# A change to a kernel

A Trainium2 kernel in raw Bass. Each change is traced through the code before it is run; then its result is given, and at the end why.

## The inputs

The reference program's inputs, by name, type and shape:

~~~text
x: float32 [4, 1024, 512]
cond_1024: float32 [4, 512]
L1_cond_Wx: float32 [512, 2048]
L1_cond_Wh: float32 [512, 2048]
L1_cond_b: float32 [2048]
L2_cond_W_f: float32 [512, 512]
L2_cond_b_f: float32 [512]
L2_cond_W_i: float32 [512, 512]
L2_cond_b_i: float32 [512]
L2_cond_W_h: float32 [512, 512]
L2_cond_b_h: float32 [512]
L3_cond_Wx: float32 [512, 2048]
L3_cond_Wh: float32 [512, 2048]
L3_cond_b: float32 [2048]
~~~

## The kernel

This version passes the check below. Parts that the changes do not touch are left out, as marked.

~~~python
import concourse.bass as bass
from concourse import mybir
from contextlib import ExitStack
F32 = mybir.dt.float32
F16 = mybir.dt.float16
BF16 = mybir.dt.bfloat16
I32 = mybir.dt.int32
ALU = mybir.AluOpType
ACT = mybir.ActivationFunctionType
AX = mybir.AxisListType
B, T, D = 4, 1024, 512
P = 128
NC = D // P
Q = 32
NJ = P // Q
G4 = 4 * D
NG = 4 * NC
TB = T // P
U = 8
UB = U * B
ROUNDS = T // U
XCOLS = T * B
V = 4
VB = V * B
BETWEEN = 3
SUMS = NC * B
PREP = 6
XTAIL = 2 * UB
NF = NC // 2
AHEAD = V
AB = P
# ... lines 32 to 38 stand in the diff
H_SCALE = 2.0 ** 7
W_TOP = 2.0 ** 13
BIG = 3.0e38
class Sems:
    def __init__(self, nc, ctx, prefix, names):
        self.h = {n: ctx.enter_context(nc.semaphore(prefix + n)) for n in names.split()}
    def __getitem__(self, n):
        return self.h[n]
def in_chip_order():
    at = 0
    for chunk, gate, n in RUNS:
        yield at, slice(gate, gate + n), slice(chunk, chunk + NF)
        at += n * NF
def load_weight(dst, src, sp, sem, chunks=range(NC)):
    v = src.rearrange("(k p) (g m) -> p k g m", p=P, g=4)
    for k in chunks:
        for at, gates, units in in_chip_order():
# ... lines 56 to 58 left out
def load_and_sparsify(nc, m, x, cond, lstm_loads, small):
    with ExitStack() as ctx:
        s = Sems(nc, ctx, "a_", "x0 x1 cond weights id0 tp cpv cps one absd recs recl expd thd zs cum le "
                                "hot gat gate2 msk upd recp small")
        tp = [ctx.enter_context(nc.psum_tensor(f"tp{i}", [P, 512], F32)) for i in range(8)]
        PART = 4
# ... lines 65 to 74 left out
        def xt(n):
            b, c = divmod(n, NC)
            return m.xa[:, c, 0:XCOLS].rearrange("p (t b) -> p b t", b=B)[:, b, :]
        @block.sync
        def _(sp):
            for k in range(B * TB // PART):
                if k >= 2:
                    sp.wait_ge(s["tp"], PART * (k - 1))
                b, half = divmod(k, TB // PART)
                sp.dma_start(ring[:, (k % 2) * PART:(k % 2 + 1) * PART, :],
                             x[b, half * PART * P:(half + 1) * PART * P, :].rearrange("(n p) d -> p n d", p=P)).then_inc(s[f"x{k % 2}"], 16)
                if k == 1:
                    with nc.allow_non_contiguous_dma(reason="small vectors, features to partitions"):
                        for c in range(NC):
                            sp.dma_start(m.cond[:, c, :], cond[:, c * P:(c + 1) * P].rearrange("b p -> p b")).then_inc(s["cond"], 16)
# ... lines 90 to 97 left out
        def _(pool):
# ... lines 99 to 104 left out
            for i in range(2, n_tiles + 3):
# ... lines 106 to 111 left out
                if i >= 3:
                    n = i - 3
                    pool.wait_ge(s["msk"], n + 1)
                    nc.gpsimd.tensor_tensor(xt(n), xt(n), gm[:, n % 2, :], ALU.mult).then_inc(s["upd"], 1)
        @block.tensor
        def _(pe):
            pe.wait_ge(s["id0"], 2)
            for n in range(B * TB):
# ... lines 120 to 124 left out
                for c in range(NC):
                    last = nc.tensor.transpose(tp[n % 8][:, c * P:(c + 1) * P], ring[:, n % (2 * PART), c * P:(c + 1) * P], m.ident[:])
                last.then_inc(s["tp"], 1)
        def out_of(n):
            b, tb = divmod(n, TB)
# ... lines 130 to 132 left out
        def _(act):
# ... lines 134 to 148 left out
            for i in range(n_tiles + 2):
                b, c = divmod(i, NC)
# ... lines 151 to 162 left out
        def _(dve):
# ... lines 164 to 167 left out
            def reciprocal(n):
                dve.wait_ge(s["absd"], n + 1)
                nc.vector.reciprocal(col(1, n), col(0, n)).then_inc(s["recl"], 1)
                dve.wait_ge(s["recl"], n + 1)
                nc.vector.tensor_scalar(col(2, n), col(1, n), 2.0, None, ALU.mult).then_inc(s["recs"], 1)
            def reciprocal_pi(n):
                dve.wait_ge(s["expd"], n + 1)
                nc.vector.reciprocal(col(4, n), col(3, n)).then_inc(s["recp"], 1)
            def cumulate(n):
                b, c = divmod(n, NC)
                dve.wait_ge(s["thd"], n + 1)
                nc.vector.tensor_tensor_scan(pi[n % 2], running, pi[n % 2], 0.0, ALU.mult, ALU.add).then_inc(s["cum"], 1)
# ... lines 180 to 182 left out
                nc.vector.tensor_scalar(mk[:, n % 2, 1:T + 1], pi[n % 2], 0.001, m.cond[:, c, b:b + 1], ALU.add, ALU.is_le).then_inc(s["le"], 1)
            def mask(n):
                dve.wait_ge(s["hot"], n + 1)
                nc.vector.tensor_tensor_reduce(out=dd[n % 2], in0=dd[n % 2], in1=ax[n % 4], scale=1.0, scalar=0.0, op0=ALU.mult,
                                               op1=ALU.add, accum_out=col(5, n)).then_inc(s["gat"], 1)
                dve.wait_ge(s["gat"], n + 1)
                nc.vector.scalar_tensor_tensor(col(6, n), mk[:, n % 2, T:T + 1], BIG, col(5, n), ALU.mult, ALU.add).then_inc(s["gate2"], 1)
# ... lines 190 to 192 left out
                nc.vector.tensor_scalar(gm[:, n % 2, :], ax[n % 4], col(6, n), 1.0, ALU.is_ge, ALU.add).then_inc(s["msk"], 1)
            dve.wait_ge(s["cond"], 16 * NC)
            for i in range(n_tiles + 3):
                b, c = divmod(i, NC)
                if c == 0 and b < B:
                    for n in range(b * TB, (b + 1) * TB, 2):
                        dve.wait_ge(s["tp"], n + 1)
                        dst, src = out_of(n)
                        nc.vector.tensor_copy(dst, src).then_inc(s["cpv"], 1)
                if i < n_tiles:
                    reciprocal(i)
                if 2 <= i < n_tiles + 2:
                    cumulate(i - 2)
                if 1 <= i <= n_tiles:
                    reciprocal_pi(i - 1)
                if i >= 3:
                    mask(i - 3)
def lstm(nc, m, tag, x_all, weights, wh, b, wh_there, front=None):
    with ExitStack() as ctx:
        s = Sems(nc, ctx, tag, "bias biasd biasp exponent usual sxb xh xscaled xhi xw sq root prep zero br0 ones amaxk amax amaxall cond dbl hi lo "
# ... lines 213 to 219 stand in the diff
        H = sbt("H", [P, V, NC, Q], F16)
        HH = sbt("HH", [P, 2, V, NC * B])
        XC = sbt("XC", [P, NC, VB])
        SXB = sbt("SXB", [P, NC, VB])
        XH = sbt("XH", [P, 2, NC, Q], F16)
        ONES = sbt("ONES", [P, Q], BF16)
        BR = sbt("BR", [P, NJ, NG * Q], BF16)
        BF = sbt("BF", [NJ, NG * Q])
        BP = sbt("BP", [NJ, 3, NG * Q], BF16)
        GT = sbt("GT", [P, NG, Q])
        CS = sbt("CS", [P, NC, B])
        one_sig = sbt("one_sig", [P, 1])
        low, one_less, em = sbt("low", [P, 1]), sbt("one_less", [P, 1]), sbt("em", [P, 1])
        amaxk = sbt("amaxk", [P, 2 * NC])
        sums = sbt("sums", [P, SUMS])
        amax, amaxall = sbt("amax", [P, 2]), sbt("amaxall", [P, 2])
        usual_i = sbt("usual_i", [P, 1], I32)
        root, e2, rcp, rcpm, sc, sch, sx, common, inv, half_inv = (
            sbt(n, [P, 1]) for n in ("root", "e2", "rcp", "rcpm", "sc", "sch", "sx", "common", "inv", "half_inv"))
        class Half:
            def __init__(self, name, chunk):
                at = 0 if chunk == 0 else GA
                self.ks = range(chunk, chunk + NF)
                self.chunks = slice(chunk, chunk + NF)
                self.cols = slice(chunk * B, (chunk + NF) * B)
                self.banks = [pst(f"P{name}{i}") for i in range(2)]
                self.at, self.gif, self.o = at, (at, at + 3 * NF), (at + 3 * NF, at + 4 * NF)
                pre, state = pst("PRE" + name), sbt("GB" + name, [P, 6 * M])
                self.pre_gif, self.pre_o = (pre[:, 0:3 * M], None) if chunk == 0 else (pre[:, M:4 * M], None)
                self.pre = pre
                blocks = state[:].rearrange("p (n m) -> p n m", m=M)
                self.tanhs = state[:].rearrange("p (n two m) -> p n two m", two=2, m=M)[:, :, 0, :]
                self.i_f, self.g_c, self.c = self.tanhs[:, 1:3, :], blocks[:, 0:2, :], blocks[:, 1, :]
                self.products = sbt("PR" + name, [P, 2, M])[:]
                self.tanh_c = tanhs_c[:, chunk * B:(chunk + NF) * B]
                self.sig_o = sbt("SIGO" + name, [P, M])
        tanhs_c = pst("TC")
        first, second = Half("A", 0), Half("B", NF)
# ... lines 258 to 264 stand in the diff
        second.pre_o = first.pre[:, 3 * M:4 * M]
        wx_sb, stage, w16, wx16, junk = weights
        xt = x_all[:, 0:NC * XCOLS].rearrange("p (c n) -> p c n", c=NC)
        xt_ahead = x_all[:, 2 * VB:2 * VB + NC * XCOLS].rearrange("p (c n) -> p c n", c=NC)
        block = ctx.enter_context(nc.Block())
        tile_cols = lambda w, k, j, lo, hi: w[:, k, :].rearrange("p (gc j i) -> p gc j i", j=NJ, i=Q)[:, lo:hi, j, :]
        by_unit = lambda a: a.rearrange("p (c b) -> p c b", b=B)
        g_cols = lambda w, k: w[:, k, :].rearrange("p (h n) -> p h n", h=2)[:, :, 0:NF * P]
        parts = lambda a: a.rearrange("p c (u s b) -> p c u s b", s=2, b=B)
        def all_rounds(eng, a_round):
            if not front:
                with eng.Fori(0, ROUNDS) as r:
                    a_round(r)
                return
            with eng.Fori(0, AHEAD) as r:
                a_round(r)
            with eng.Fori(1, ROUNDS // RPB) as block:
                with eng.Fori(0, RPB) as c:
                    a_round(eng.snap(block * RPB + c), c, block)
# ... lines 284 to 288 left out
        def _(sp):
            if front:
                for dst, src in front.loads:
                    sp.dma_start(dst, src).then_inc(s["next"], 16)
            for k in range(wh_there, NC):
                load_weight(stage, wh, sp, s[f"wh{k}"], [k])
            with nc.allow_non_contiguous_dma(reason="the bias in the order of the column tiles"):
                v = b.rearrange("(g c j i) -> j g c i", g=4, j=NJ, i=Q)
                for at, gates, units in in_chip_order():
                    for g in range(gates.start, gates.stop):
                        here = (at + (g - gates.start) * NF) * Q
                        sp.dma_start(BF[:, here:here + NF * Q].rearrange("p (c i) -> p c i", c=NF),
                                     v[:, g, units, :]).then_inc(s["bias"], 16)
            sp.wait_ge(s["br0"], 1)
            for part in range(3):
                sp.wait_ge(s["biasd"], 3 + 2 * part - (part == 2))
                for j in range(NJ):
# ... lines 306 to 312 stand in the diff
                        sp.wait_ge(s["stored"], 16 * (1 + RPB * EARLY))
# ... lines 314 to 319 stand in the diff
            def parts_of_x(x, buf, n):
                by_step = lambda a: a.rearrange("p c (u b) -> p c u b", b=B)
                hi, lo = parts(XH[:, buf])[:, :, :, 0, :], parts(XH[:, buf])[:, :, :, 1, :]
                nc.gpsimd.tensor_tensor(XC[:], x, SXB[:], ALU.mult).then_inc(s["xscaled"], 1)
                nc.gpsimd.tensor_tensor(hi, by_step(x), by_step(SXB[:]), ALU.mult).then_inc(s["xhi"], 1)
                pool.wait_ge(s["xscaled"], n)
                pool.wait_ge(s["xhi"], n)
                nc.gpsimd.tensor_tensor(lo, by_step(XC[:]), hi, ALU.subtract).then_inc(s["xh"], 1)
# ... lines 328 to 334 stand in the diff
            for k in range(NC):
                pool.wait_ge(s["amaxk"], k + 1)
                nc.gpsimd.tensor_scalar(g_cols(stage, k), g_cols(stage, k), 2.0, None, ALU.mult).then_inc(s["dbl"], 1)
            for k in range(NC):
                pool.wait_ge(s["amaxk"], NC + k + 1)
                nc.gpsimd.tensor_scalar(g_cols(wx_sb, k), g_cols(wx_sb, k), 2.0, None, ALU.mult).then_inc(s["dbl"], 1)
            pool.wait_ge(s["amax"], 2)
            nc.gpsimd.partition_all_reduce(amaxall[:], amax[:], P, bass.bass_isa.ReduceOp.max).then_inc(s["amaxall"], 1)
            pool.wait_ge(s["sxb"], 2)
            for n in range(2):
# ... lines 345 to 355 stand in the diff
                    pool.wait_ge(s["xh"], pool.snap(r * 2 + (v + 2)))
                    parts_of_x(xt_ahead[:, :, bass.ds(r * UB + v * VB, VB)], v, pool.snap(r * 2 + (v + 3)))
                    ready = pool.snap(r * U + (v * V + V + 1))
                    pool.wait_ge(s["h_a"], ready)
# ... lines 360 to 377 stand in the diff
            half_cols = lambda half: slice(half.at * Q, (half.at + GA) * Q)
            def bias_product(half, buf):
                for j in range(NJ):
                    nc.tensor.matmul(half.banks[buf][Q * j:Q * (j + 1), 0:GA * Q], ONES[:], BR[:, j, half_cols(half)],
                                     start=True, stop=False, skip_group_check=True)
            def x_product(half, buf, k, part):
                for j in range(NJ):
                    last = nc.tensor.matmul(half.banks[buf][Q * j:Q * (j + 1), 0:GA * Q], XH[:, buf, k, :],
                                            wx16[:, k, part, j, half_cols(half)], start=False, stop=False, skip_group_check=True)
                return last
            def h_product(half, buf, u, k, part):
                rows = 2 * B * (u + 1)
                for j in range(NJ):
                    last = nc.tensor.matmul(half.banks[buf][Q * j:Q * j + rows, 0:GA * Q], H[:, u, k, 0:rows],
                                            w16[:, part, k, j, half_cols(half)], start=False,
                                            stop=(k == NC - 1 and part == 1), skip_group_check=True)
                return last
            x_order = [(half, k, part) for half in (first, second) for k in range(NC) for part in range(2)]
            of_first = [(k, part) for k in first.ks for part in range(2)]
            of_second = [(k, part) for k in second.ks for part in range(2)]
            in_between, rest = of_first[:BETWEEN], of_first[BETWEEN:]
            def turn(n):
                w, k = divmod(n, NC)
                if n >= len(turned):
                    pe.wait_ge(s["cw"], n - len(turned) + 1)
                for h in range(NC):
                    last = nc.tensor.transpose(turned[n % len(turned)][:, h * P:(h + 1) * P],
                                               front.natural[:, w * NC + h, k * P:(k + 1) * P], m.ident[:])
                last.then_inc(s["tw"], 1)
            if front:
                pe.wait_ge(s["next"], 16 * len(front.loads))
# ... lines 409 to 416 left out
            pe.wait_ge(s["cond"], 1)
            for k in range(NC):
                for half in (first, second):
                    for j in range(NJ):
                        last = nc.tensor.matmul(half.banks[0][Q * j:Q * j + B, 0:GA * Q], CS[:, k, :],
                                                tile_cols(stage, k, j, half.at, half.at + GA),
                                                start=False, stop=False, skip_group_check=True)
                last.then_inc(s["cond"], 1)
            pe.wait_ge(s["hi"], 2 * NC)
            pe.wait_ge(s["lo"], 2 * NC)
            pe.wait_ge(s["xh"], 1)
            for half, k, part in x_order:
                last = x_product(half, 0, k, part)
            last.then_inc(s["xw"], 1)
            if front:
                for n in range(len(turned), 3 * NC):
                    turn(n)
                pe.wait_ge(s["cw"], 3 * NC)
            def a_round(r, c=None, block=None):
                for v in range(2):
                    for u in range(V):
                        now = pe.snap(r * U + (v * V + u + 1))
                        pe.wait_ge(s["h_a"], now)
                        for k, part in of_first:
                            h_product(first, v, u, k, part)
                        for k, part in in_between:
                            h_product(second, v, u, k, part)
                        pe.wait_ge(s["h_b"], now)
                        for k, part in of_second:
                            last = h_product(first, v, u, k, part)
                        last.then_inc(s["gates_a"], 1)
                        for k, part in rest + of_second:
                            last = h_product(second, v, u, k, part)
                        last.then_inc(s["gates_b"], 1)
                        if u == 0:
                            pe.wait_ge(s["xh"], pe.snap(r * 2 + (v + 2)))
                            bias_product(first, 1 - v)
                            bias_product(second, 1 - v)
                        for half, k, part in x_order[4 * u:4 * u + 4]:
# ... lines 456 to 470 stand in the diff
        def _(act):
            for n in range(SUMS):
                piece = slice(n * T, (n + 1) * T)
                if n >= 8:
                    act.wait_ge(s["sq"], n - 7)
                nc.scalar.activation(junk[:, n % 8, :], x_all[:, piece], ACT.Square, accum_out=sums[:, n:n + 1]).then_inc(s["sq"], 1)
            act.wait_ge(s["amaxall"], 1)
            nc.scalar.activation(root[:], amaxall[:, 1:2], ACT.Sqrt).then_inc(s["root"], 1)
            act.wait_ge(s["prep"], PREP)
            act.wait_ge(s["sq"], SUMS)
            wh_arrived(act)
            for k in range(NC):
                act.wait_ge(s["dbl"], k + 1)
                for j in range(NJ):
                    last = nc.scalar.activation(w16[:, 0, k, j, :].rearrange("p (gc i) -> p gc i", i=Q),
                                                tile_cols(stage, k, j, 0, NG), ACT.Copy, scale=sch[:])
                last.then_inc(s["hi"], 1)
            for k in range(NC):
                act.wait_ge(s["dbl"], NC + k + 1)
                act.wait_ge(s["lo"], k + 1)
                act.wait_ge(s["cond"], k + 2)
                for j in range(NJ):
                    last = nc.scalar.activation(wx16[:, k, 0, j, :].rearrange("p (gc i) -> p gc i", i=Q),
                                                tile_cols(wx_sb, k, j, 0, NG), ACT.Copy, scale=sc[:])
                last.then_inc(s["hi"], 1)
            if front:
                for n in range(3 * NC):
                    w, k = divmod(n, NC)
                    act.wait_ge(s["tw"], NC * (w + 1))
# ... lines 500 to 505 stand in the diff
                        act.wait_ge(s["pre_a"], now)
                        nc.scalar.activation(first.tanhs, first.pre_gif.rearrange("p (n m) -> p n m", n=3), ACT.Tanh,
                                             scale=half_scale).then_inc(s["g_a"], 1)
                        act.wait_ge(s["pre_b"], now)
                        nc.scalar.activation(first.sig_o[:], first.pre_o, ACT.Sigmoid, scale=scale)
                        act.wait_ge(s["c_a"], now)
                        nc.scalar.activation(first.tanh_c, first.c, ACT.Tanh, scale=0.5).then_inc(s["tc_a"], 1)
                        nc.scalar.activation(second.tanhs, second.pre_gif.rearrange("p (n m) -> p n m", n=3), ACT.Tanh,
                                             scale=half_scale).then_inc(s["g_b"], 1)
                        act.wait_ge(s["preo_b"], now)
                        nc.scalar.activation(second.sig_o[:], second.pre_o, ACT.Sigmoid, scale=scale)
                        act.wait_ge(s["c_b"], now)
# ... lines 518 to 526 stand in the diff
            with act.If(usual != 0):
                steps(1.0 / (W_TOP * H_SCALE), 0.5 / (W_TOP * H_SCALE))
            with act.Else():
                steps(inv[:], half_inv[:])
        @block.vector
        def _(dve):
            nc.vector.memset(first.c, 0.0).then_inc(s["zero"], 1)
            nc.vector.memset(second.c, 0.0).then_inc(s["zero"], 1)
            nc.vector.memset(H[:], 0.0).then_inc(s["zero"], 1)
            nc.vector.memset(SXB[:], 1.0).then_inc(s["sxb"], 1)
            for k in range(NC):
                wh_arrived(dve, [k])
                nc.vector.tensor_reduce(amaxk[:, k:k + 1], stage[:, k, :], AX.X, ALU.max, apply_absolute_value=True).then_inc(s["amaxk"], 1)
            for k in range(NC):
                nc.vector.tensor_reduce(amaxk[:, NC + k:NC + k + 1], wx_sb[:, k, :], AX.X, ALU.max, apply_absolute_value=True).then_inc(s["amaxk"], 1)
            dve.wait_ge(s["amaxk"], 2 * NC)
            nc.vector.tensor_reduce(amax[:, 0:1], amaxk[:], AX.X, ALU.max, apply_absolute_value=True).then_inc(s["amax"], 1)
            dve.wait_ge(s["sq"], SUMS)
            nc.vector.tensor_reduce(amax[:, 1:2], sums[:], AX.X, ALU.max, apply_absolute_value=True).then_inc(s["amax"], 1)
            dve.wait_ge(s["bias"], 16 * 8)
            g_bias = BF[:].rearrange("p (h n) -> p h n", h=2)[:, :, 0:NF * Q]
            nc.vector.tensor_scalar(g_bias, g_bias, 2.0, None, ALU.mult).then_inc(s["biasd"], 1)
# ... lines 549 to 555 left out
            nc.vector.scalar_tensor_tensor(low[:], e2[:], USUAL[1], low[:], ALU.is_le, ALU.mult).then_inc(s["exponent"], 1)
            nc.vector.tensor_scalar(one_less[:], e2[:], -1.0, 1.0, ALU.mult, ALU.add).then_inc(s["exponent"], 1)
            dve.wait_ge(s["exponent"], 5)
            nc.vector.scalar_tensor_tensor(e2[:], one_less[:], low[:], e2[:], ALU.mult, ALU.add).then_inc(s["exponent"], 1)
# ... lines 560 to 564 left out
            nc.vector.scalar_tensor_tensor(low[:], em[:], H_SCALE, low[:], ALU.is_le, ALU.mult).then_inc(s["exponent"], 1)
            nc.vector.reciprocal(rcp[:], e2[:]).then_inc(s["exponent"], 1)
            nc.vector.reciprocal(rcpm[:], em[:]).then_inc(s["exponent"], 1)
            dve.wait_ge(s["exponent"], 11)
            nc.vector.tensor_copy(usual_i[:], low[:]).then_inc(s["usual"], 1)
            nc.vector.tensor_scalar(sc[:], rcp[:], W_TOP, None, ALU.mult).then_inc(s["prep"], 1)
            nc.vector.tensor_scalar(sx[:], rcpm[:], H_SCALE * H_SCALE, None, ALU.mult).then_inc(s["prep"], 1)
            nc.vector.tensor_scalar(sch[:], rcpm[:], rcp[:], W_TOP * H_SCALE, ALU.mult, ALU.mult).then_inc(s["prep"], 1)
            nc.vector.tensor_scalar(common[:], rcpm[:], rcp[:], W_TOP * H_SCALE * H_SCALE, ALU.mult, ALU.mult).then_inc(s["prep"], 1)
            nc.vector.tensor_scalar(inv[:], em[:], e2[:], 1.0 / (W_TOP * H_SCALE * H_SCALE), ALU.mult, ALU.mult).then_inc(s["prep"], 1)
            nc.vector.tensor_scalar(half_inv[:], em[:], e2[:], 0.5 / (W_TOP * H_SCALE * H_SCALE), ALU.mult, ALU.mult).then_inc(s["prep"], 1)
            dve.wait_ge(s["prep"], PREP)
            nc.vector.tensor_scalar(CS[:].rearrange("p c b -> p (c b)"), m.cond[:].rearrange("p c b -> p (c b)"), common[:], None,
                                    ALU.mult).then_inc(s["cond"], 1)
            dve.wait_ge(s["sxb"], 1)
            nc.vector.tensor_scalar(SXB[:], SXB[:], sx[:], None, ALU.mult).then_inc(s["sxb"], 1)
            dve.wait_ge(s["biasd"], 1)
            nc.vector.tensor_scalar(BF[:], BF[:], common[0:NJ, :], None, ALU.mult).then_inc(s["biasd"], 1)
# ... lines 583 to 590 left out
            for k in range(NC):
                dve.wait_ge(s["hi"], k + 1)
                for j in range(NJ):
                    view = lambda part: w16[:, part, k, j, :].rearrange("p (gc i) -> p gc i", i=Q)
                    last = nc.vector.scalar_tensor_tensor(view(1), tile_cols(stage, k, j, 0, NG), sch[:], view(0), ALU.mult, ALU.subtract)
                last.then_inc(s["lo"], 1)
            for k in range(NC):
                dve.wait_ge(s["hi"], NC + k + 1)
                for j in range(NJ):
                    view = lambda part: wx16[:, k, part, j, :].rearrange("p (gc i) -> p gc i", i=Q)
                    last = nc.vector.scalar_tensor_tensor(view(1), tile_cols(wx_sb, k, j, 0, NG), sc[:], view(0), ALU.mult, ALU.subtract)
                last.then_inc(s["lo"], 1)
# ... lines 603 to 605 left out
            def transposed(half, v, cols):
                lo, hi = cols
                return nc.vector.transpose(GT[:, lo:hi, :].rearrange("p g n -> p (g n)"), half.banks[v][:, (lo - half.at) * Q:(hi - half.at) * Q])
            def both_parts(dst, u, cols):
                lo, hi = cols
                at = 2 * B * u
                return nc.vector.tensor_tensor(by_unit(dst), GT[:, lo:hi, at:at + B], GT[:, lo:hi, at + B:at + 2 * B], ALU.add)
            def multiply(half):
                return nc.vector.scalar_tensor_tensor(half.products, half.i_f, 1.0, half.g_c, ALU.add, ALU.mult)
            def new_c(half):
                return nc.vector.scalar_tensor_tensor(half.c, half.products[:, 1, :], 0.5, half.products[:, 0, :], ALU.mult, ALU.add)
            def next_h(half, u):
                at = 2 * B * ((u + 1) % V)
                return H[:, (u + 1) % V, half.chunks, at:at + 2 * B]
            def whole_h(half, v, u):
                return nc.vector.tensor_tensor(HH[:, v, u, half.cols], half.sig_o[:], half.tanh_c, ALU.mult)
            def high_h(half, u):
                return nc.vector.scalar_tensor_tensor(next_h(half, u)[:, :, 0:B], by_unit(half.sig_o[:]), H_SCALE, by_unit(half.tanh_c),
                                                      ALU.mult, ALU.mult)
            def low_h(half, v, u):
# ... lines 626 to 644 stand in the diff
                        dve.wait_ge(s["tr_a"], now)
                        both_parts(first.pre_gif, u, first.gif).then_inc(s["pre_a"], 1)
                        dve.wait_ge(s["gates_b"], now)
                        transposed(second, v, second.gif).then_inc(s["tr_b"], 1)
                        dve.wait_ge(s["g_a"], now)
                        multiply(first).then_inc(s["pr_a"], 1)
                        dve.wait_ge(s["tr_b"], now)
                        both_parts(pre_o_and_gif, u, o_and_gif).then_inc(s["pre_b"], 1)
                        dve.wait_ge(s["pr_a"], now)
                        new_c(first).then_inc(s["c_a"], 1)
                        transposed(second, v, second.o).then_inc(s["to_b"], 1)
                        dve.wait_ge(s["to_b"], now)
                        both_parts(second.pre_o, u, second.o).then_inc(s["preo_b"], 1)
                        dve.wait_ge(s["tc_a"], now)
                        whole_h(first, v, u)
                        high_h(first, u).then_inc(s["hi_a"], 1)
                        dve.wait_ge(s["g_b"], now)
                        multiply(second).then_inc(s["pr_b"], 1)
                        dve.wait_ge(s["hi_a"], now)
                        low_h(first, v, u).then_inc(s["h_a"], 1)
                        dve.wait_ge(s["pr_b"], now)
                        new_c(second).then_inc(s["c_b"], 1)
                        dve.wait_ge(s["tc_b"], now)
                        whole_h(second, v, u)
# ... lines 669 to 686 stand in the diff
        return self.kept[0, c, :, lo * AB:hi * AB]
    def stored_infos(self, c):
        return self.kept[1, c, :, 0:LATE * AB]
    def ratios(self, c, lo, hi):
        return self.m.xb[:, c, lo * AB:hi * AB]
def gated_scan(nc, m, front, pad, weights, wx, wh, ahead):
    with ExitStack() as ctx:
        s = Sems(nc, ctx, "g_", "next z f cand gs rg fn inm ni tail ln one lc ex0 ex1 sn hid sum out "
                                + " ".join(f"r{c}" for c in range(NC)) + " n0 n1")
        sbt = lambda n, shape, dt=F32: ctx.enter_context(nc.sbuf_tensor("g_" + n, shape, dt))
        banks = [ctx.enter_context(nc.psum_tensor(f"g_z{i}", [P, 512], F32)) for i in range(3)]
        FIC, GS = sbt("FIC", [P, 3, NC, AB]), sbt("GS", [P, NC, AB])
        LC = sbt("LC", [P, 2, T + 1])
        ni_buf = [m.scratch[:, i * XCOLS:(i + 1) * XCOLS] for i in range(2)]
        block = ctx.enter_context(nc.Block())
        row = lambda a, b: a.rearrange("p (t b) -> p b t", b=B)[:, b, :]
        lr = lambda c: m.xb[:, c, 0:XCOLS]
        last_cols = slice(LATE * AB, (LATE + 1) * AB)
        @block.sync
        def _(sp):
            for c in range(NC):
                done = EARLY if c == 0 else 0
                sp.dma_start(front.ratios(c, done, LATE), front.stored_ratios(c, done, LATE)).then_inc(s[f"r{c}"], 16)
                if c < 2:
                    sp.dma_start(ni_buf[c][:, 0:LATE * AB], front.stored_infos(c)).then_inc(s[f"n{c % 2}"], 16)
            for c in range(2, NC):
                sp.wait_ge(s["sn"], (c - 1) * B)
                sp.wait_ge(s["hid"], (c - 1) * B)
                sp.dma_start(ni_buf[c % 2][:, 0:LATE * AB], front.stored_infos(c)).then_inc(s[f"n{c % 2}"], 16)
            sp.wait_ge(s["z"], 3)
            sp.wait_ge(s["out"], NF * B)
            load_weight(weights[0], wx, sp, s["next"])
            sp.wait_ge(s["out"], (NC - 1) * B)
            load_weight(weights[1], wh, sp, s["next"], range(ahead))
            sp.wait_ge(s["next"], 16 * len(RUNS) * (NC + ahead))
        @block.gpsimd
        def _(pool):
            nc.gpsimd.memset(pad, 0.0)
            for q in range(NC * B):
                c, b = divmod(q, B)
                pool.wait_ge(s["sum"], q + 1)
                nc.gpsimd.tensor_tensor(row(lr(c), b), row(lr(c), b), row(m.xa[:, c, 0:XCOLS], b), ALU.add).then_inc(s["out"], 1)
        @block.tensor
        def _(pe):
            for w in range(3):
                for c in range(NC):
                    for k in range(NC):
                        last = nc.tensor.matmul(banks[w][:, c * AB:(c + 1) * AB], front.wt[:, w, k, c * P:(c + 1) * P],
                                                m.xa[:, k, last_cols], start=(k == 0), stop=(k == NC - 1))
                last.then_inc(s["z"], 1)
        @block.scalar
        def _(act):
            for w, f in enumerate((ACT.Sigmoid, ACT.Sigmoid, ACT.Identity)):
                act.wait_ge(s["z"], w + 1)
                for c in range(NC):
                    last = nc.scalar.activation(FIC[:, w, c], banks[w][:, c * AB:(c + 1) * AB], f, bias=m.bias2[:, w, c:c + 1])
                last.then_inc(s["f" if w < 2 else "cand"], 1)
            def logarithm(c):
# ... lines 745 to 747 left out
                nc.scalar.activation(lr(c), lr(c), ACT.Ln, bias=m.eps[:]).then_inc(s["ln"], 1)
            def exponentials(c, b, q):
                act.wait_ge(s["lc"], q + 1)
                lc = LC[:, q % 2]
                nc.scalar.activation(row(lr(c), b), lc[:, 0:T], ACT.Exp, scale=-1.0, bias=lc[:, T:T + 1]).then_inc(s["ex0"], 1)
# ... lines 753 to 761 left out
        def _(dve):
            nc.vector.memset(LC[:, :, 0:1], 0.0).then_inc(s["one"], 1)
            dve.wait_ge(s["f"], 2)
            nc.vector.scalar_tensor_tensor(GS[:], FIC[:, 0], 1e-8, FIC[:, 1], ALU.add, ALU.add).then_inc(s["gs"], 1)
            dve.wait_ge(s["gs"], 1)
            nc.vector.reciprocal(GS[:], GS[:]).then_inc(s["rg"], 1)
            dve.wait_ge(s["rg"], 1)
            nc.vector.tensor_tensor(m.xb[:, :, last_cols], FIC[:, 0], GS[:], ALU.mult).then_inc(s["fn"], 1)
            nc.vector.tensor_tensor(FIC[:, 1], FIC[:, 1], GS[:], ALU.mult).then_inc(s["inm"], 1)
            dve.wait_ge(s["inm"], 1)
            dve.wait_ge(s["cand"], 1)
            nc.vector.tensor_tensor(FIC[:, 2], FIC[:, 2], FIC[:, 1], ALU.mult).then_inc(s["ni"], 1)
# ... lines 774 to 776 left out
            def log_scan(c, b, q):
# ... lines 778 to 780 left out
                nc.vector.tensor_tensor_scan(LC[:, q % 2, 1:T + 1], running, row(lr(c), b), 0.0, ALU.mult, ALU.add).then_inc(s["lc"], 1)
            def hidden_scan(c, b, q):
                ni = row(ni_buf[c % 2], b)
                if b == 0:
                    if c >= 2:
                        dve.wait_ge(s["hid"], (c - 1) * B)
                    nc.vector.tensor_copy(ni_buf[c % 2][:, last_cols], FIC[:, 2, c]).then_inc(s["tail"], 1)
# ... lines 788 to 790 left out
                nc.vector.tensor_tensor(ni, ni, row(lr(c), b), ALU.mult).then_inc(s["sn"], 1)
                dve.wait_ge(s["sn"], q + 1)
                nc.vector.tensor_tensor_scan(row(lr(c), b), running, ni, 0.0, ALU.mult, ALU.add).then_inc(s["hid"], 1)
                dve.wait_ge(s["hid"], q + 1)
                dve.wait_ge(s["ex1"], q + 1)
                nc.vector.scalar_tensor_tensor(row(lr(c), b), LC[:, q % 2, 1:T + 1], m.cond[:, c, b:b + 1], row(lr(c), b),
                                               ALU.mult, ALU.add).then_inc(s["sum"], 1)
            items = [(c, b, c * B + b) for c in range(NC) for b in range(B)]
            log_scan(*items[0])
            for q, item in enumerate(items):
# ... lines 801 to 803 left out
def store(nc, m, out):
    with ExitStack() as ctx:
        s = Sems(nc, ctx, "s_", "tp cpv cps out")
        tp = [ctx.enter_context(nc.psum_tensor(f"s_tp{i}", [P, 512], F32)) for i in range(8)]
# ... lines 808 to 810 left out
        def _(pe):
            for n in range(B * TB):
                b, tb = divmod(n, TB)
                if n >= 8:
                    pe.wait_ge(s["cpv"] if n % 2 == 0 else s["cps"], (n - 8) // 2 + 1)
                for c in range(NC):
                    src = m.xb[:, c, 0:XCOLS].rearrange("p (t b) -> p b t", b=B)[:, b, tb * P:(tb + 1) * P]
                    last = nc.tensor.transpose(tp[n % 8][:, c * P:(c + 1) * P], src, m.ident[:])
                last.then_inc(s["tp"], 1)
# ... lines 820 to 830 left out
        def _(sp):
            for n in range(0, B * TB, 2):
                b, tb = divmod(n, TB)
# ... lines 834 to 837 left out
class Memory:
    def __init__(self, nc, ctx):
        sbt = lambda n, shape: ctx.enter_context(nc.sbuf_tensor(n, shape, F32))
        self.xa_all = sbt("xa", [P, NC * XCOLS + XTAIL])
        self.xb_all = sbt("xb", [P, NC * XCOLS + XTAIL])
        self.scratch = sbt("scratch", [P, 14 * T])
        self.xa = self.xa_all[:, 0:NC * XCOLS].rearrange("p (c n) -> p c n", c=NC)
        self.xb = self.xb_all[:, 0:NC * XCOLS].rearrange("p (c n) -> p c n", c=NC)
        self.ident = sbt("ident", [P, P])
        self.cond = sbt("cond", [P, NC, B])
        self.bias2 = sbt("bias2", [P, 3, NC])
        self.eps = sbt("eps", [P, 1])
        self.one = sbt("one", [P, 1])
        self.small = sbt("small", [P, 7 * B * NC])
# ... lines 852 to 861 left out
def program(nc, x, cond, wx1, wh1, b1, wf, bf, wi, bi, wh, bh, wx3, wh3, b3, out):
    with ExitStack() as ctx:
        m = Memory(nc, ctx)
        weights1, weights3 = m.lstm_weights(m.xb_all), m.lstm_weights(m.xa_all)
        front = Front(nc, m, (wf, wi, wh), (bf, bi, bh))
        ahead = ((NC - 1) * XCOLS - NC * G4) // G4
        load_and_sparsify(nc, m, x, cond, [(weights1[0], wx1), (weights1[1], wh1)], front.small)
        lstm(nc, m, "p_", m.xa_all, weights1, wh1, b1, NC, front)
        gated_scan(nc, m, front, m.xb_all[:, NC * XCOLS:], weights3, wx3, wh3, ahead)
# ... lines 871 to 889 left out
~~~

## The check

Each version is built for the chip and then run in the instruction-level simulator with its race detector on. The run must end, and the outputs must be finite and agree with the reference within bounds. A version can fail by a data race, a semaphore race, a deadlock, NaN or inf, wrong values, a read of memory that it has not written, or a refusal by the build. The simulator fills memory that was never written with NaN and refuses most reads of bytes that still belong to an earlier tile. The race detector takes semaphore waits and drains, with what follows from them, as order. Queue order serves between TensorE's matmuls and transposes, except in the row-tile case below; on another engine it does not order a compute instruction's write after an earlier compute instruction's read, whatever the distance. It also counts as data races, when nothing orders them, two engines on one PSUM bank and 32-partition quadrant, reads included; two matmuls from different row tiles of one tiling mode into one bank and quadrant; and two Pool instructions in which different Q7 cores both read or both write the same 16 partitions, the cores being counted from each operand's start partition. A wait on an engine's compute instruction covers its earlier compute instructions. Most reads of SBUF or PSUM bytes last written under another tensor's name are refused, padding included.

## Change 1, to the kernel above

~~~diff
--- before.py
+++ after.py
@@ -32,7 +32,8 @@
 LATE = T * B // AB - 1
 RPB = AB // UB
 EARLY = LATE - 2
-GATES_AT = ((0, 2), (0, 3), (1, 0))
+Z_AFTER = (0, 3, 6, 8, 10, 12)
+TURNS = ((0, 32), (32, 80), (80, AB))
 RUNS = ((0, 3, 1), (0, 0, 3), (NF, 3, 1), (NF, 0, 3))
 GA = NG // 2
 USUAL = (2.0 ** -6, 1.0)
@@ -213,7 +214,7 @@
                                "gates_a tr_a pre_a g_a pr_a c_a tc_a hi_a h_a "
                                "gates_b tr_b to_b pre_b preo_b g_b pr_b c_b tc_b hi_b h_b xadd "
                                + " ".join(f"wh{k}" for k in range(wh_there, NC))
-                               + (" z chunk fic fi1 gsum rec inorm ninfo stored tw cw next" if front else ""))
+                               + (" z chunk0 chunk1 chunk2 fic gsum rec ci ninfo stored tw cw next" if front else ""))
         sbt = lambda n, shape, dt=F32: ctx.enter_context(nc.sbuf_tensor(tag + n, shape, dt))
         pst = lambda n: ctx.enter_context(nc.psum_tensor(tag + n, [P, 512], F32))
         M = NF * B
@@ -258,7 +259,6 @@
         if front:
             Z = pst("Z")
             FIC, GS, NORM = sbt("FIC", [P, 3, AB]), sbt("GS", [P, AB]), sbt("NORM", [P, 2, AB])
-            EPS = sbt("EPS", [P, AB])
             turned = first.banks[1:] + second.banks[1:] + [first.pre, second.pre, tanhs_c, Z]
         assert first.o[1] == second.gif[0]
         first.pre_o, pre_o_and_gif, o_and_gif = second.pre[:, 0:M], second.pre[:, 0:4 * M], (first.o[0], second.gif[1])
@@ -306,7 +306,16 @@
                     sp.dma_start(BR[part:part + 1, j, :], BP[j:j + 1, part, :]).then_inc(s["biasp"], 16)
             sp.wait_ge(s["biasp"], 16 * 3 * NJ)
             if front:
+                sp.wait_ge(s["cw"], 3 * NC)
+                sp.wait_ge(s["lo"], NC)
+                sp.wait_ge(s["cond"], NC + 1)
+                for w in range(3):
+                    sp.dma_start(front.chunk(w), front.wt_chunk(w, 0)).then_inc(s[f"chunk{w}"], 16)
                 for n in range(AHEAD, ROUNDS):
+                    if n + 1 < ROUNDS:
+                        sp.wait_ge(s["fic"], 2 * (n - AHEAD) + 2)
+                        for w in range(3):
+                            sp.dma_start(front.chunk(w), front.wt_chunk(w, (n + 1) % RPB)).then_inc(s[f"chunk{w}"], 16)
                     sp.wait_ge(s["ninfo"], n - AHEAD + 1)
                     sp.dma_start(front.stored(n % RPB, n // RPB - 1), NORM[:]).then_inc(s["stored"], 16)
                     if n == ROUNDS - 2:
@@ -314,6 +323,8 @@
                         for c in range(1):
                             sp.dma_start(front.ratios(c, 0, EARLY), front.stored_ratios(c, 0, EARLY)).then_inc(s["next"], 16)
                 sp.wait_ge(s["stored"], 16 * (1 + ROUNDS - AHEAD))
+                for w in range(3):
+                    sp.wait_ge(s[f"chunk{w}"], 16 * (ROUNDS - AHEAD))
                 sp.wait_ge(s["next"], 16 * (len(front.loads) + 1))
         @block.gpsimd
         def _(pool):
@@ -328,7 +339,7 @@
             nc.gpsimd.memset(BR[:], 0.0).then_inc(s["br0"], 1)
             nc.gpsimd.memset(ONES[:], 0.0).then_inc(s["ones"], 1)
             if front:
-                nc.gpsimd.memset(EPS[:], 1e-8).then_inc(s["stored"], 16)
+                nc.gpsimd.memset(NORM[:], 0.0).then_inc(s["stored"], 16)
             nc.gpsimd.memset(HH[:], 0.0).then_inc(s["xadd"], 2)
             pool.wait_ge(s["ones"], 1)
             nc.gpsimd.memset(ONES[0:3, :].rearrange("p (u s b) -> p u s b", s=2, b=B)[:, :, 0, :], 1.0).then_inc(s["ones"], 1)
@@ -345,11 +356,7 @@
                 if n:
                     pool.wait_ge(s["xh"], n)
                 parts_of_x(xt[:, :, n * VB:(n + 1) * VB], n, n + 1)
-            if front:
-                pool.wait_ge(s["cw"], 3 * NC)
             def a_round(r, c=None, block=None):
-                if c is not None:
-                    nc.gpsimd.tensor_copy(front.chunk, front.wt_chunk(c)).then_inc(s["chunk"], 1)
                 for v in range(2):
                     done = pool.snap(r * 2 + (v + 1))
                     pool.wait_ge(s["xw"], done)
@@ -360,18 +367,6 @@
                     pool.wait_ge(s["h_b"], ready)
                     here = xt[:, :, bass.ds(r * UB + v * VB, VB)].rearrange("p c (u b) -> p c u b", b=B)
                     nc.gpsimd.tensor_tensor(here, here, HH[:, v].rearrange("p u (c b) -> p c u b", b=B), ALU.add).then_inc(s["xadd"], 1)
-                    if c is not None and v == 0:
-                        front_n = pool.snap(r - (AHEAD - 1))
-                        pool.wait_ge(s["fic"], front_n)
-                        nc.gpsimd.tensor_tensor(GS[:], FIC[:, 0], FIC[:, 1], ALU.add).then_inc(s["fi1"], 1)
-                        pool.wait_ge(s["fi1"], front_n)
-                        nc.gpsimd.tensor_tensor(GS[:], GS[:], EPS[:], ALU.add).then_inc(s["gsum"], 1)
-                        pool.wait_ge(s["rec"], front_n)
-                        nc.gpsimd.tensor_tensor(FIC[:, 1], FIC[:, 1], GS[:], ALU.mult).then_inc(s["inorm"], 1)
-                        pool.wait_ge(s["stored"], pool.snap(r * 16 - 16 * (AHEAD - 1)))
-                        nc.gpsimd.tensor_tensor(NORM[:, 0], FIC[:, 0], GS[:], ALU.mult)
-                        pool.wait_ge(s["inorm"], front_n)
-                        nc.gpsimd.tensor_tensor(NORM[:, 1], FIC[:, 2], FIC[:, 1], ALU.mult).then_inc(s["ninfo"], 1)
             all_rounds(pool, a_round)
         @block.tensor
         def _(pe):
@@ -456,15 +451,17 @@
                             last = x_product(half, 1 - v, k, part)
                         if u == V - 1:
                             last.then_inc(s["xw"], 1)
-                        if c is not None and (v, u) in GATES_AT:
-                            w = GATES_AT.index((v, u))
-                            if w == 0:
+                        step = v * V + u
+                        if c is not None and step + 1 < len(Z_AFTER):
+                            if step == 0:
                                 pe.wait_ge(s["xadd"], pe.snap(r * 2 + 2))
-                                pe.wait_ge(s["chunk"], pe.snap(r - (AHEAD - 1)))
-                            for k in range(NC):
-                                last = nc.tensor.matmul(Z[:, w * AB:(w + 1) * AB], front.chunk[:, w * NC + k, :],
+                            for n in range(Z_AFTER[step], Z_AFTER[step + 1]):
+                                w, k = divmod(n, NC)
+                                if k == 0:
+                                    pe.wait_ge(s[f"chunk{w}"], pe.snap(r * 16 - 16 * (AHEAD - 1)))
+                                last = nc.tensor.matmul(Z[:, w * AB:(w + 1) * AB], front.chunk(w)[:, k, :],
                                                         xt[:, k, bass.ds(block * AB - AB, AB)], start=(k == 0), stop=(k == NC - 1))
-                            if w == 2:
+                            if step + 2 == len(Z_AFTER):
                                 last.then_inc(s["z"], 1)
             all_rounds(pe, a_round)
         @block.scalar
@@ -500,6 +497,8 @@
                     nc.scalar.activation(front.wt[:, w, k, :], turned[n % len(turned)][:], ACT.Copy).then_inc(s["cw"], 1)
             def steps(scale, half_scale):
                 nc.scalar.activation(one_sig[:], m.eps[:], ACT.Sigmoid)
+                def gate(w, f, c):
+                    return nc.scalar.activation(FIC[:, w], Z[:, w * AB:(w + 1) * AB], f, bias=m.bias2[:, w, bass.ds(c, 1)])
                 def a_round(r, c=None, block=None):
                     for u in range(U):
                         now = act.snap(r * U + (u + 1))
@@ -518,9 +517,10 @@
                         nc.scalar.activation(second.tanh_c, second.c, ACT.Tanh, scale=0.5).then_inc(s["tc_b"], 1)
                         if c is not None and u == V:
                             act.wait_ge(s["z"], act.snap(r - (AHEAD - 1)))
-                            for w, f in enumerate((ACT.Sigmoid, ACT.Sigmoid, ACT.Identity)):
-                                last = nc.scalar.activation(FIC[:, w], Z[:, w * AB:(w + 1) * AB], f, bias=m.bias2[:, w, bass.ds(c, 1)])
-                            last.then_inc(s["fic"], 1)
+                            gate(0, ACT.Sigmoid, c)
+                            gate(1, ACT.Sigmoid, c).then_inc(s["fic"], 1)
+                        if c is not None and u == V + 1:
+                            gate(2, ACT.Identity, c).then_inc(s["fic"], 1)
                 all_rounds(act, a_round)
             act.wait_ge(s["usual"], 1)
             usual = act.value_load(usual_i[0:1, 0:1], min_val=0, max_val=1)
@@ -626,19 +626,31 @@
                 nxt = next_h(half, u)
                 return nc.vector.scalar_tensor_tensor(nxt[:, :, B:2 * B], by_unit(HH[:, v, u, half.cols]), H_SCALE, nxt[:, :, 0:B],
                                                       ALU.mult, ALU.subtract)
+            def ratios(r, place):
+                front_n = dve.snap(r - (AHEAD - 1))
+                if place == 0:
+                    dve.wait_ge(s["fic"], dve.snap(r * 2 + (1 - 2 * AHEAD)))
+                    nc.vector.scalar_tensor_tensor(GS[:], FIC[:, 0], 1e-8, FIC[:, 1], ALU.add, ALU.add).then_inc(s["gsum"], 1)
+                    dve.wait_ge(s["gsum"], front_n)
+                if place < len(TURNS):
+                    lo, hi = TURNS[place]
+                    nc.vector.reciprocal(GS[:, lo:hi], GS[:, lo:hi]).then_inc(s["rec"], 1)
+                    return
+                dve.wait_ge(s["fic"], dve.snap(r * 2 + (2 - 2 * AHEAD)))
+                nc.vector.tensor_tensor(FIC[:, 1], FIC[:, 2], FIC[:, 1], ALU.mult).then_inc(s["ci"], 1)
+                dve.wait_ge(s["stored"], dve.snap(r * 16 - 16 * (AHEAD - 1)))
+                dve.wait_ge(s["rec"], dve.snap(r * 3 + (3 - 3 * AHEAD)))
+                nc.vector.tensor_tensor(NORM[:, 0], FIC[:, 0], GS[:], ALU.mult)
+                dve.wait_ge(s["ci"], front_n)
+                nc.vector.tensor_tensor(NORM[:, 1], FIC[:, 1], GS[:], ALU.mult).then_inc(s["ninfo"], 1)
             def a_round(r, c=None, block=None):
                 for v in range(2):
                     for u in range(V):
                         now = dve.snap(r * U + (v * V + u + 1))
                         if u == 0:
                             dve.wait_ge(s["xadd"], dve.snap(r * 2 + (v + 1)))
-                        if c is not None and v == 1 and u >= 2:
-                            if u == 2:
-                                dve.wait_ge(s["gsum"], dve.snap(r - (AHEAD - 1)))
-                            part = GS[:, (u - 2) * AB // 2:(u - 1) * AB // 2]
-                            last = nc.vector.reciprocal(part, part)
-                            if u == 3:
-                                last.then_inc(s["rec"], 1)
+                        if c is not None and v == 1 and u > 0:
+                            ratios(r, u - 1)
                         dve.wait_ge(s["gates_a"], now)
                         transposed(first, v, first.gif).then_inc(s["tr_a"], 1)
                         transposed(first, v, first.o)
@@ -669,18 +681,21 @@
                         high_h(second, u).then_inc(s["hi_b"], 1)
                         dve.wait_ge(s["hi_b"], now)
                         low_h(second, v, u).then_inc(s["h_b"], 1)
+                if c is not None:
+                    ratios(r, V - 1)
             all_rounds(dve, a_round)
             dve.wait_ge(s["xadd"], 2 * ROUNDS + 2)
 class Front:
     def __init__(self, nc, m, weights, biases):
         self.m, self.natural, self.wt = m, m.natural_weights(), m.turned_weights()
-        self.chunk = m.xb[:, 1, 0:3 * NC * P].rearrange("p (n h) -> p n h", h=P)
         self.kept = nc.dram_tensor("kept", (2, NC, P, T * B), F32, kind="Internal").ap()
         units = lambda v: v.rearrange("(c p) -> p c", p=P)
         self.loads = [(self.natural[:, w * NC:(w + 1) * NC, :], a.rearrange("(h p) d -> p h d", p=P)) for w, a in enumerate(weights)]
         self.small = [(m.bias2[:, w, :], units(v)) for w, v in enumerate(biases)]
-    def wt_chunk(self, c):
-        return self.wt.rearrange("p w k h -> p (w k) h")[:, :, bass.ds(c * P, P)]
+    def chunk(self, w):
+        return self.m.xb[:, 1, w * NC * P:(w + 1) * NC * P].rearrange("p (k h) -> p k h", h=P)
+    def wt_chunk(self, w, c):
+        return self.wt[:, w, :, c * P:(c + 1) * P]
     def stored(self, c, block):
         return self.kept[:, c, :, block * AB:(block + 1) * AB].rearrange("w p n -> p w n")
     def stored_ratios(self, c, lo, hi):
~~~

### Trace

1. The hunks in order.
 - Constants: `GATES_AT` goes. `Z_AFTER = (0, 3, 6, 8, 10, 12)` and `TURNS` (columns 0-32, 32-80, 80-128) come.
 - Semaphores: `chunk` becomes `chunk0..2`, `fi1` and `inorm` go, `ci` comes. 13 front names replace 12.
 - `EPS` is dropped.
 - SP: a first load of three chunks, reloads every round, and a final wait on each chunk semaphore.
 - Pool: the memset that gives `stored` its first 16 now fills `NORM`. The `cw` wait, the chunk copy and the five front operations go.
 - PE: the Z products are spread over steps 0 to 4, with a wait per gate.
 - ACT: gates 0 and 1 at u=4, gate 2 at u=5, two `fic` increments per round.
 - DVE: `ratios` at steps 5, 6, 7 and at the end of the round.
 - Front: `chunk(w)` and `wt_chunk(w, c)`.

2. Constants. ROUNDS is 128, RPB is 4, AHEAD is 4, LATE is 31, EARLY is 29. Front rounds are r=4..127, with c = r % 4 and block = r // 4.

3. Shapes. `chunk(w)` is 512 columns of `m.xb[:, 1, ...]`, viewed [P, 4, 128]. `wt_chunk` is `wt[:, w, :, c*P:(c+1)*P]`, also [P, 4, 128]. Element [k, h] is the old `chunk[w*NC + k]`. The last dimension is contiguous on both sides, both are F32, and the partitions come from dim 0, so a DMA from SP is legal.

4. Which bytes does the early chunk load overwrite? In `gated_scan`, `wx` is loaded once 2 units of `xa` are out and `range(ahead)`, 2 chunks of `wh`, once 3 are out. That puts `wx_sb` at columns 0-8191 and `stage` from 8192 in the matching layout. Chunk columns 4096-5631 are then in `wx_sb[:, 2]`, whose last DVE reader gives `lo` = 7. SP waits only for `lo` >= 4. Is the read of `wx_sb` unordered?
 `turned` has 1+1+4 = 6 banks. PE waits `lo` >= 8 and `hi` >= 8, runs the x products, and only then turns 6..11. ACT waits `tw` >= 12 before its last copies, and SP waits `cw` >= 12. So `cw` = 12 implies `lo` = 8 through PE. ACT's own reads of `wx_sb` precede its `cw` copies. The suspicion closes at `pe.wait_ge(s["lo"], 2 * NC)`. Were the chunk in `stage` instead, the `cond` >= 5 and `lo` >= 4 waits cover its stage readers. The layout lines of `Memory` are left out, but the same region was already written by Pool in the rounds.
 Does the earlier timing hurt in rounds 0-3? No printed line of those rounds touches `wx_sb`. The source `wt` is complete at `cw` = 12.

5. Chunk counts. The first load gives 16. At n=4, SP waits `fic` >= 2 and loads (4+1)%4 = 1, giving 32. At n=126 it waits `fic` >= 246 and loads 127%4 = 3, giving 16*124. n=127 skips. PE waits `r*16 - 48`: 16 at r=4, 32 at r=5, 1984 at r=127. The end wait is 16*124 = 1984, which agrees. Is only one DMA per chunk semaphore in flight? The reload follows `fic`, which follows `z`, which follows PE's wait on the previous full count. The same chain puts PE's reads before the overwrite. The Trainium skill's DMA page warns about two DMAs in flight sharing one semaphore; here they do not.

6. PE slices. Step 0 takes n=0-2, step 1 n=3-5, step 2 n=6-7, step 3 n=8-9, step 4 n=10-11 and `z`. k is 0 at n=0, 4, 8, and each of those waits for its chunk. Groups w=0, 1, 2 in bank Z are sequential, so a `start` never clears the bits of an open group (the skill's PSUM page has it clear the whole bank per quadrant). Matmuls in between go to other banks. `xadd` >= 2r+2 is met by the first 2 plus two per earlier round; columns `block*AB - AB` to `block*AB` lie at or below 32r, so they are finished, and steps 1 to 4 read columns no one writes any more.

7. Z between PE and ACT. Gate 2 reads Z after ACT step 5, under the `z` wait of u=4 on the same queue. PE writes Z again at step 0 of the next round, after `chunk0`, which SP loaded after both `fic` increments. No collision. The first Z product at r=4 comes after `pe.wait_ge(s["cw"], 3 * NC)`, so the turned copy out of Z is over.

8. Counts on ACT and DVE. `fic`: r=4 gives 1 then 2. DVE place 0 waits 2r-7 = 1, place 3 waits 2r-6 = 2; at r=127, 247 and 248, and ACT has made 2*124 = 248. Both increments come from ACT in program order, so no wait can be met by the wrong one. `rec`: three per round, wait 3r-9 = 3 at r=4. `gsum`, `ci` and `ninfo` count r-3.

9. DVE hazards inside a round. Place 0 writes GS from FIC 0 and 1; gate 1's increment covers gate 0. The `gsum` wait orders all three reciprocals behind it and also the later in-place write of `FIC[:, 1]` behind the sum's read. The slices tile 0-128 exactly. Place 3 waits `rec` before reading GS, and `ci` before reading the product. Value: FIC2*FIC1/(FIC0+1e-8+FIC1), as before.

10. Across rounds. Is the next GS write ordered after the two NORM multiplies that read GS? The chunk chain does not do it, since SP reloads before it waits for `ninfo`. But DVE waits on its own `tr_a` in step 0 of the next round, and that wait covers the earlier DVE instructions. Closed at `dve.wait_ge(s["tr_a"], now)`. ACT rewrites FIC after `act.wait_ge(s["c_b"], now)` of the next round, which covers DVE's reads of FIC at the round's end.

11. NORM. Pool's memset gives 16, and DVE's first write waits 16*4-48 = 16. At r=5 it waits 32, the first store complete, so the DMA's read is over. SP stores after `ninfo`. The final 16*(1+124) agrees. The ratio reload at n=126 goes to `xb[:, 0]`, apart from the chunks in `xb[:, 1]`.

12. Pool's removed lines. Did the `cw` wait guard anything else? Pool's rounds write XC, XH and `xt`; XH waits on `xw`, and the turning reads none of them. No printed line still waits on `fi1`, `inorm` or the old `chunk`.

13. Deadlock. ACT at step 4 needs `z`; PE's tail of step 4 needs `xh` = 2r+3, from Pool's v=0 work, which needs `xw` = 2r+1 and the previous round. Nothing there needs DVE step 5. SP at n needs `fic` of round n, then `ninfo` of round n, and PE at n+1 needs only the reload before that. DVE's `stored` wait is for the previous round's store, already issuable. No cycle.

14. Legality. `scalar_tensor_tensor` takes F32 SBUF operands with an immediate, as in `gated_scan`. The bias slice `bass.ds(c, 1)` is unchanged in form. More `snap` values live on DVE, whose limit the printed lines do not show. Space shrinks.

15. Weighing. No fault was found. The riskiest new access is the early DMA into `wx_sb`'s bytes, closed by `sp.wait_ge(s["cw"], 3 * NC)` through PE's `lo` wait. The next is GS rewritten on DVE, closed by the `tr_a` wait. The forecast is that the version passes, with the omitted layout lines and register use as the remaining doubt.

Verdict before the run: it passes the check (chance of passing: 87 in 100).

### Result

The version passed the check. It also gave the right result on a Trainium2 chip.

## Why change 1 passed

A near version failed with a data race:

~~~text
PsumBankConflict: PSUM bank conflict (core 0): PE WRITE(p_Z) and the earlier Activation READ(p_Z) both use PSUM bank 7, partitions 0-31, and nothing orders them: the earlier instruction is Activation instruction #331 and engine PE is only synchronized with Activation instructions through #330.
Prior Instruction I-3971 : ACT Activation out=[dt.float32@p_FIC_set:[[384, 128], [1, 128]]] in=[dt.float32@p_Z_set:[[512, 128], [1, 128]], dt.float32@bias2_set:R[Activation_tmp_3969][[12, 128], [1, 1]], 1, 0] func=ActivationFunctionType.Sigmoid  update:S[p_fic]++1
[cut]
~~~

From that version to this one (the hunks that bear on the fault; 4 others are left out):

~~~diff
--- before.py
+++ after.py
@@ -33,7 +33,6 @@
 RPB = AB // UB
 EARLY = LATE - 2
-Z_STEPS = 6
-Z_PER_STEP = 3 * NC // Z_STEPS
-TURNS = ((0, 48), (48, 96), (96, AB))
+Z_AFTER = (0, 3, 6, 8, 10, 12)
+TURNS = ((0, 32), (32, 80), (80, AB))
 RUNS = ((0, 3, 1), (0, 0, 3), (NF, 3, 1), (NF, 0, 3))
 GA = NG // 2
@@ -315,6 +314,6 @@
                 for n in range(AHEAD, ROUNDS):
                     if n + 1 < ROUNDS:
+                        sp.wait_ge(s["fic"], 2 * (n - AHEAD) + 2)
                         for w in range(3):
-                            sp.wait_ge(s["fic"], 3 * (n - AHEAD) + w + 1)
                             sp.dma_start(front.chunk(w), front.wt_chunk(w, (n + 1) % RPB)).then_inc(s[f"chunk{w}"], 16)
                     sp.wait_ge(s["ninfo"], n - AHEAD + 1)
@@ -454,8 +453,8 @@
                             last.then_inc(s["xw"], 1)
                         step = v * V + u
-                        if c is not None and step < Z_STEPS:
+                        if c is not None and step + 1 < len(Z_AFTER):
                             if step == 0:
                                 pe.wait_ge(s["xadd"], pe.snap(r * 2 + 2))
-                            for n in range(step * Z_PER_STEP, (step + 1) * Z_PER_STEP):
+                            for n in range(Z_AFTER[step], Z_AFTER[step + 1]):
                                 w, k = divmod(n, NC)
                                 if k == 0:
@@ -463,6 +462,6 @@
                                 last = nc.tensor.matmul(Z[:, w * AB:(w + 1) * AB], front.chunk(w)[:, k, :],
                                                         xt[:, k, bass.ds(block * AB - AB, AB)], start=(k == 0), stop=(k == NC - 1))
-                                if k == NC - 1:
-                                    last.then_inc(s["z"], 1)
+                            if step + 2 == len(Z_AFTER):
+                                last.then_inc(s["z"], 1)
             all_rounds(pe, a_round)
         @block.scalar
@@ -515,9 +516,10 @@
                         act.wait_ge(s["c_b"], now)
                         nc.scalar.activation(second.tanh_c, second.c, ACT.Tanh, scale=0.5).then_inc(s["tc_b"], 1)
-                        if c is not None and u % 2 == 1 and u < Z_STEPS:
-                            w, f = u // 2, (ACT.Sigmoid, ACT.Sigmoid, ACT.Identity)[u // 2]
-                            act.wait_ge(s["z"], act.snap(r * 3 + (w + 1 - 3 * AHEAD)))
-                            nc.scalar.activation(FIC[:, w], Z[:, w * AB:(w + 1) * AB], f,
-                                                 bias=m.bias2[:, w, bass.ds(c, 1)]).then_inc(s["fic"], 1)
+                        if c is not None and u == V:
+                            act.wait_ge(s["z"], act.snap(r - (AHEAD - 1)))
+                            gate(0, ACT.Sigmoid, c)
+                            gate(1, ACT.Sigmoid, c).then_inc(s["fic"], 1)
+                        if c is not None and u == V + 1:
+                            gate(2, ACT.Identity, c).then_inc(s["fic"], 1)
                 all_rounds(act, a_round)
             act.wait_ge(s["usual"], 1)
~~~

The place that could most easily have broken is the Z bank, which holds all three gates. PE writes it and ACT reads it within one round.

In the near version `last.then_inc(s["z"], 1)` fired after each gate, and ACT read a gate at u = 1, 3 and 5. With two products per step, gate 0 was complete at step 1. ACT then read it behind the `tc_b` tanh, and at step 2 PE began gate 1. PE's latest tie to ACT there was `h_b`, which follows that tanh but not the gate read behind it. The message fits: PE is synchronized through #330, and the gate read is #331. It prints a Sigmoid that updates `p_fic`; that this is gate 0 is likely, since no offset is shown.

Disjoint columns do not help. The message and the Trainium skill's PSUM page both count bank and quadrant, and the page reports a hardware error for a TensorE write against a ScalarE read.

Now `if step + 2 == len(Z_AFTER):` gives the one `z` after product 11, in step 4. ACT waits for it before gate 0, so no Z write of the round remains. The next write, at step 0 of the next round, waits for `chunk0`. SP loads that only after `sp.wait_ge(s["fic"], 2 * (n - AHEAD) + 2)`, which covers gate 2.

The trace in hindsight. The forecast was right. Steps 6 and 7 decided it: all twelve products precede the single `z`, and the next Z write follows both `fic` increments through `chunk0`. Step 15 put the early DMA and the GS rewrite first, while the near version broke on Z. Step 4 took the place of `wx_sb` from the loads in `gated_scan`, since the layout lines are left out, and step 14 left register use open. The pass settles for this build that the registers suffice and that the checker finds the chunk loads ordered. The correct chip run is separate evidence that the result is right there.

To carry over. When matmuls into one PSUM bank and quadrant are spread over several steps, check that no other engine reads any part of them until the last matmul has signalled, or that the next matmul there waits for that read; and check that the next round's first write waits for the last read, not merely for an earlier instruction on the reader's queue.
